# A change to a kernel

A Trainium2 kernel in raw Bass. Each change is traced through the code before it is run; then its result is given, and at the end why.

## The inputs

From the reference program:

~~~python
kernel_name = 'mk_recurrent_d1_jaxref_r8_d65e1a'
~~~

The reference program's inputs, by name, type and shape:

~~~text
L0_attn_x: float32 [4, 512, 128]
L0_attn_Wq: float32 [128, 4096]
L0_attn_Wk: float32 [128, 4096]
L0_attn_Wv: float32 [128, 4096]
L0_attn_Wo: float32 [4096, 128]
L0_attn_bo: float32 [128]
L0_ffn_wqkv: float32 [2, 128, 1536]
L0_ffn_q_scale: float32 [2, 64]
L0_ffn_k_scale: float32 [2, 64]
L0_ffn_wo: float32 [2, 512, 128]
L0_ffn_ln_g: float32 [2, 128]
L0_ffn_ln_b: float32 [2, 128]
L0_ffn_w1: float32 [2, 128, 682]
L0_ffn_b1: float32 [2, 682]
L0_ffn_w2: float32 [2, 341, 128]
L0_ffn_b2: float32 [2, 128]
~~~

## The kernel

This version passes the check below. Parts that the changes do not touch are left out, as marked.

~~~python
import concourse.bass as bass
from concourse import mybir
from contextlib import ExitStack
FP32 = mybir.dt.float32
I32 = mybir.dt.int32
ALU = mybir.AluOpType
ACT = mybir.ActivationFunctionType
AX_X = mybir.AxisListType.X
BATCH, SEQ, DIM = 4, 512, 128
TOKENS = BATCH * SEQ
P = 128
LH, LD = 64, 64
LSCALE = LD ** -0.5
LEPS = 1e-6
DEPTH, FH, FD, WIN = 2, 8, 64, 64
INNER = FH * FD
HID = int(DIM * 4 * 2 / 3)
QK_SCALE = 8.0
LN_EPS = 1e-5
NORM_FLOOR_SQ = 1e-24
MASKED = -1e30
RSQRT_GUESS = 0x5F3759DF + 1
CT = 64
CHUNKS = TOKENS // (2 * CT)
HALF = P // 2
QT = SEQ // P
UNITS = DEPTH * BATCH
HID_TILES = [(f * P, min(P, HID - f * P)) for f in range(-(-HID // P))]
LANES = 2
KEYS = WIN + P
def nth(i, per_turn, k=0):
    return i * per_turn + k + 1
# ... lines 33 to 35 left out
RSQRT_STEPS = 11
def rsqrt(nc, dve, y, x, work, stepped, before):
    steps = [lambda: nc.vector.tensor_scalar(work.bitcast(I32), x.bitcast(I32), 1, -1,
                                             ALU.logical_shift_right, ALU.bitwise_xor),
             lambda: nc.vector.tensor_scalar(y.bitcast(I32), work.bitcast(I32), RSQRT_GUESS, None, ALU.add)]
    for _ in range(3):
        steps += [lambda: nc.vector.scalar_tensor_tensor(out=work, in0=y, scalar=-0.5, in1=y,
                                                         op0=ALU.mult, op1=ALU.mult),
                  lambda: nc.vector.tensor_tensor(work, work, x, ALU.mult),
                  lambda: nc.vector.scalar_tensor_tensor(out=y, in0=work, scalar=1.5, in1=y,
                                                         op0=ALU.add, op1=ALU.mult)]
    for k, step in enumerate(steps):
        step().then_inc(stepped, 1)
        dve.wait_ge(stepped, before + k + 1)
def build(nc, x, wq, wk, wv, wo, bo, wqkv, q_scale, k_scale, fwo, ln_g, ln_b,
          w1, b1, w2, b2, rot, out):
    with ExitStack() as ctx:
        def sb(name, shape, dtype=FP32, scope=ctx):
            return scope.enter_context(nc.sbuf_tensor(name, shape, dtype))
        keep = {
            "x_tok": sb("x_tok", [P, CHUNKS, DIM]),
            "xn_t": sb("xn_t", [P, TOKENS]),
            "gate": sb("gate", [P, CHUNKS, DIM]),
            "ident": sb("ident", [P, P]),
            "lin_w": sb("lin_w", [P, 3, LH * LD]),
            "psum": ctx.enter_context(nc.psum_tensor("psum", [P, 8, 512], FP32)),
            "lin_w_in": ctx.enter_context(nc.semaphore("lin_w_in")),
        }
        with ExitStack() as scope:
            keep["res"] = sb("res", [P, BATCH, SEQ], FP32, scope)
# ... lines 66 to 68 left out
        linear_branch(nc, keep, wo, bo, out)
class GateWeights:
    W_DMAS = 2 + len(HID_TILES)
    VEC_DMAS = DEPTH * (2 + 3 + 2 * len(HID_TILES))
    VECS = 3 + 2 * len(HID_TILES)
    def __init__(self, nc, scope, wqkv, q_scale, k_scale, fwo, ln_g, ln_b, w1, b1, w2, b2, rot):
        def sb(name, shape):
            return scope.enter_context(nc.sbuf_tensor(name, shape, FP32))
        def sem(name):
            return scope.enter_context(nc.semaphore(name))
# ... lines 79 to 99 left out
    def load_first(self, sp):
        _, q_scale, k_scale, _, ln_g, ln_b, _, b1, _, b2, rot = self.dram
        self.load_layer(sp, 0, lambda name: None)
        sp.dma_start(self.rot[:, :, :, :, :].rearrange("p a b t d -> p (a b t d)"), rot).then_inc(self.tab_in, 16)
        sp.wait_ge(self.vec_zero, 1)
        for layer in range(DEPTH):
            for n, scale in enumerate((q_scale, k_scale)):
                sp.dma_start(self.qk_gain[:, layer, n, :], scale[layer].partition_broadcast(P)) \
                    .then_inc(self.vec_in, 16)
            for n, src in enumerate((ln_g, ln_b, b2)):
                sp.dma_start(self.vec[:, layer, n:n + 1], src[layer].unsqueeze(1)).then_inc(self.vec_in, 16)
            for part in range(2):
                for f, (f0, m) in enumerate(HID_TILES):
                    n = 3 + part * len(HID_TILES) + f
                    sp.dma_start(self.vec[0:m, layer, n:n + 1],
                                 b1[layer][part * HID + f0:part * HID + f0 + m].unsqueeze(1)).then_inc(self.vec_in, 16)
def normalise_input(nc, keep, x, weights):
    x_tok, xn_t, res, ident, psum = (keep[n] for n in ("x_tok", "xn_t", "res", "ident", "psum"))
    x_by_chunk = x.rearrange("b t d -> (b t) d").rearrange("(h c s) d -> h s c d", h=2, s=CT)
    with ExitStack() as ctx:
        def sb(name, shape):
            return ctx.enter_context(nc.sbuf_tensor(name, shape, FP32))
        def sem(name):
            return ctx.enter_context(nc.semaphore(name))
        xc = sb("xc", [P, CHUNKS, DIM])
        xsq = sb("xsq", [P, CHUNKS, DIM])
        stat = sb("stat", [P, 4, CHUNKS])
        x_in = sem("x_in")
# ... lines 128 to 130 left out
        turned, xn_t_ready = sem("turned"), sem("xn_t_ready")
        block = ctx.enter_context(nc.Block())
        def per_token(row):
            return stat[:, row, :].unsqueeze(2).broadcast_to([P, CHUNKS, DIM])
        @block.sync
        def _(sp):
            for h in range(2):
                sp.dma_start(x_tok[h * HALF:(h + 1) * HALF, :, :], x_by_chunk[h]).then_inc(x_in, 16)
            weights.load_first(sp)
        @block.gpsimd
        def _(pool):
            nc.gpsimd.memset(weights.vec[:, :, :], 0.0).then_inc(weights.vec_zero, 1)
            nc.gpsimd.memset(ident[:, :], 0.0).then_inc(ident_zero, 1)
            pool.wait_ge(ident_zero, 1)
            nc.gpsimd.affine_select(out=ident[:, :], in_=ident[:, :], compare_op=ALU.not_equal, fill=1.0,
                                    base=0, pattern=[[-1, P]], channel_multiplier=1).then_inc(ident_ready, 1)
        @block.vector
        def _(dve):
            dve.wait_ge(x_in, 32)
            nc.vector.reduce_sum(stat[:, 0, :], x_tok[:, :, :], AX_X).then_inc(stat_step, 1)
            dve.wait_ge(stat_step, 1)
            nc.vector.tensor_scalar(stat[:, 1, :], stat[:, 0, :], 1.0 / DIM, None, ALU.mult).then_inc(stat_step, 1)
            dve.wait_ge(stat_step, 2)
            nc.vector.tensor_tensor(xc[:, :, :], x_tok[:, :, :], per_token(1), ALU.subtract).then_inc(centred, 1)
            dve.wait_ge(squared, 1)
            nc.vector.reduce_sum(stat[:, 2, :], xsq[:, :, :], AX_X).then_inc(stat_step, 1)
            dve.wait_ge(stat_step, 3)
            nc.vector.tensor_scalar(stat[:, 3, :], stat[:, 2, :], 1.0 / DIM, LN_EPS, ALU.mult, ALU.add) \
                .then_inc(stat_step, 1)
            dve.wait_ge(stat_step, 4)
            rsqrt(nc, dve, stat[:, 0, :], stat[:, 3, :], stat[:, 1, :], rsqrt_step, 0)
            nc.vector.tensor_tensor(xc[:, :, :], xc[:, :, :], per_token(0), ALU.mult).then_inc(xn_ready, 1)
            dve.wait_ge(xn_t_ready, CHUNKS // 4)
            nc.vector.tensor_copy(xn_t[:, :], res[:, :, :].rearrange("p b t -> p (b t)"))
        @block.scalar
        def _(act):
            act.wait_ge(centred, 1)
            nc.scalar.activation(xsq[:, :, :], xc[:, :, :], ACT.Square).then_inc(squared, 1)
            flat = res[:, :, :].rearrange("p b t -> p (b t)")
            by_chunk = flat.rearrange("p (h c s) -> p c h s", h=2, s=CT)
            for g in range(CHUNKS // 4):
                act.wait_ge(turned, g + 1)
                src = psum[:, g, :].rearrange("p (c h s) -> p c h s", c=4, h=2)
                nc.scalar.activation(by_chunk[:, 4 * g:4 * g + 4], src, ACT.Copy).then_inc(xn_t_ready, 1)
        @block.tensor
        def _(pe):
            pe.wait_ge(ident_ready, 1)
            pe.wait_ge(xn_ready, 1)
            for c in range(CHUNKS):
                turn = nc.tensor.transpose(psum[:, c // 4, (c % 4) * P:(c % 4 + 1) * P], xc[:, c, :], ident[:, :])
                if c % 4 == 3:
                    turn.then_inc(turned, 1)
def gate_branch(nc, keep, weights, lin_w):
    res, gate, ident, psum = (keep[n] for n in ("res", "gate", "ident", "psum"))
    with ExitStack() as ctx:
        def sb(name, shape):
            return ctx.enter_context(nc.sbuf_tensor(name, shape, FP32))
        def sem(name):
            return ctx.enter_context(nc.semaphore(name))
# ... lines 190 to 199 left out
        v_tok = sb("v_tok", [P, LANES, QT, INNER])
# ... lines 201 to 238 left out
        silu_ready, gate_turned, gate_ready = sem("silu_ready"), sem("gate_turned"), sem("gate_ready")
        block = ctx.enter_context(nc.Block())
        NF = len(HID_TILES)
        VEC_DMAS, W_DMAS = weights.VEC_DMAS, weights.W_DMAS
        PAIRS_OF_SEQ = BATCH // LANES
        SPLIT_F = 1
        TILES = LANES * QT
        STEPS = 2 * TILES
        HH = FH // 2
        LANE_BANK = [2, 7]
        G_BANK = [0, 3, 5]
        A_BANK = [1, 4, 6]
        def slot_bank(s):
            return 3 + 2 * (s % 2)
        TURN_BANK = slot_bank(0)
# ... lines 254 to 256 left out
        def _(sp):
            for n, src in enumerate(lin_w):
                sp.dma_start(keep["lin_w"][:, n, :], src).then_inc(keep["lin_w_in"], 16)
            with sp.Fori(1, DEPTH) as layer:
                before = layer * PAIRS_OF_SEQ - 1
                last_use = {"wqkv": (qkv_ready, nth(before, TILES, TILES - 1)),
                            "fwo": (wo_ready, nth(before, LANES, LANES - 1)),
                            "w1": (hidden_ready, nth(before, LANES * NF, LANES * NF - 1)),
                            "w2": (w2_ready, nth(before, LANES, LANES - 1))}
                weights.load_layer(sp, layer, lambda name: sp.wait_ge(*last_use[name]))
# ... lines 267 to 314 left out
        def _(act):
# ... lines 316 to 355 left out
            def gelu(u, l, tiles=range(NF)):
                for f in tiles:
                    m = HID_TILES[f][1]
                    act.wait_ge(hidden_ready, nth(u, LANES * NF, l * NF + f))
                    nc.scalar.activation(ffn[l][0:m, f, :], psum[0:m, G_BANK[f], :], ACT.Gelu,
                                         bias=b1_sb[0:m, 1, f:f + 1]).then_inc(gelu_ready, 1)
            with act.Fori(0, DEPTH) as layer:
                with act.Fori(0, PAIRS_OF_SEQ) as b:
# ... lines 364 to 382 left out
                    gelu(u, 1)
            act.wait_ge(unit_done, UNITS)
            by_chunk = res[:, :, :].rearrange("p b t -> p (b t)").rearrange("p (h c s) -> p c h s", h=2, s=CT)
            chunks = v_tok[:, 0].rearrange("p b t -> p (b t)").rearrange("p (c h s) -> p c h s", h=2, s=CT)
            nc.scalar.activation(chunks, by_chunk, ACT.Silu).then_inc(silu_ready, 1)
            for g in range(CHUNKS // 4):
                act.wait_ge(gate_turned, g + 1)
                nc.scalar.activation(gate[:, 4 * g:4 * g + 4, :].rearrange("p c n -> p (c n)"), psum[:, g, :],
                                     ACT.Copy).then_inc(gate_ready, 1)
        @block.vector
        def _(dve):
            dve.wait_ge(tab_in, 16)
            dve.wait_ge(vec_in, VEC_DMAS * 16)
            dve.wait_ge(consts, 8)
            def shift_into(dst, src):
                nc.vector.tensor_copy(dst[0:HALF, :], src[0:HALF])
                nc.vector.memset(dst[HALF:P, 0:1], 0.0)
# ... lines 400 to 543 left out
        def _(pe):
            pe.wait_ge(consts, 8)
            def project(u, g):
                lane, t = g % LANES, g // LANES
                if g < LANES:
                    pe.wait_ge(h_ready, nth(u, LANES, lane))
                if g:
                    pe.wait_ge(sq_ready, nth(u, TILES, g - 1))
                    pe.wait_ge(v_ready, nth(u, TILES, g - 1))
                for n in range(3):
                    last = nc.tensor.matmul(psum[:, n, :], h_t[:, lane, t * P:(t + 1) * P],
                                            wqkv_sb[:, n * INNER:(n + 1) * INNER], start=True, stop=True)
                last.then_inc(qkv_ready, 1)
# ... lines 557 to 638 left out
            with pe.Fori(0, DEPTH) as layer:
                wait_alone(pe, wqkv_in, nth(layer, 16, 15))
                with pe.Fori(0, PAIRS_OF_SEQ) as b:
# ... lines 642 to 672 left out
                    project_hidden(u, 1)
            pe.wait_ge(silu_ready, 1)
            chunks = v_tok[:, 0].rearrange("p b (c n) -> p (b c) n", n=P)
            for c in range(CHUNKS):
                last = nc.tensor.transpose(psum[:, c // 4, (c % 4) * P:(c % 4 + 1) * P], chunks[:, c, :], ident[:, :])
                if c % 4 == 3:
                    last.then_inc(gate_turned, 1)
def linear_branch(nc, keep, wo, bo, out):
    x_tok, xn_t, gate, psum, lin_w = (keep[n] for n in ("x_tok", "xn_t", "gate", "psum", "lin_w"))
    NG = 4
    GH = LH // NG
    NT = 8
    GT = CT // NT
    Y_PIECE = LD // 4
    Y_BANK = 6
    UNITS_OF_TURN = [("k", 0), ("q", 0), ("k", 1), ("q", 1), ("k", 2), ("q", 2), ("k", 3), ("q", 3),
                     ("v", 0), ("v", 1), ("v", 2), ("v", 3)] + [("out", g) for g in range(NT)]
    SLOT_OF = {unit: n % 3 for n, unit in enumerate(UNITS_OF_TURN)}
    PER = {"k": NG, "q": NG, "v": NG, "out": NT}
    WEIGHT = {"q": 0, "k": 1, "v": 2}
    with ExitStack() as ctx:
        def sb(name, shape, dtype=FP32):
            return ctx.enter_context(nc.sbuf_tensor(name, shape, dtype))
        def sem(name):
            return ctx.enter_context(nc.semaphore(name))
        wo_sb = sb("wo_sb", [P, LD, DIM])
        bo_sb = sb("bo_sb", [P, DIM])
        eps_sb = sb("eps_sb", [P, 1])
        q_s = sb("q_s", [P, CT, LH])
        v_s = sb("v_s", [P, CT, LD + 2])
        o_s = sb("o_s", [P, LD, CT])
        k_acc = sb("k_acc", [P, GH, CT])
        k_sum = sb("k_sum", [P, CT])
        denom = sb("denom", [P, 2, 2, GT])
        recip = sb("recip", [P, 2, 2, GT])
        y_sb = sb("y_sb", [P, DIM])
        y_step = sb("y_step", [P, 2, DIM])
        wo_in, eps_ready = sem("lin_wo_in"), sem("eps_ready")
        filled = {kind: sem(f"{kind}_filled") for kind in PER}
        taken = {kind: sem(f"{kind}_taken") for kind in PER}
        tree_step, ksum_ready = sem("tree_step"), sem("ksum_ready")
        denom_ready, recip_ready = sem("denom_ready"), sem("recip_ready")
        y_filled, y_taken, y_chain = sem("y_filled"), sem("y_taken"), sem("y_chain")
        o_ready, stored = sem("o_ready"), sem("stored")
        block = ctx.enter_context(nc.Block())
        def slot(kind, g):
            first = 2 * SLOT_OF[kind, g]
            return psum[:, first:first + 2, :].rearrange("p a c -> p (a c)")
        def by_head(kind, g):
            return slot(kind, g).rearrange("p (n s) -> p n s", s=CT)
        def by_token(g):
            return slot("out", g).rearrange("p (s c) -> p s c", c=P)
        @block.sync
        def _(sp):
            rows = wo.rearrange("(i j) n -> i j n", j=LD)
            for h in range(2):
                sp.dma_start(wo_sb[h * HALF:(h + 1) * HALF, :, :], rows).then_inc(wo_in, 16)
            sp.dma_start(bo_sb[:, :], bo.partition_broadcast(P)).then_inc(wo_in, 16)
            out_by_chunk = out.rearrange("b t d -> (b t) d").rearrange("(h c s) d -> h c s d", h=2, s=CT)
            for c in range(CHUNKS):
                sp.wait_ge(o_ready, c + 1)
                for h in range(2):
                    sp.dma_start(out_by_chunk[h, c], x_tok[h * HALF:(h + 1) * HALF, c, :]).then_inc(stored, 16)
            sp.wait_ge(stored, CHUNKS * 2 * 16)
        @block.gpsimd
        def _(pool):
            nc.gpsimd.memset(eps_sb[:, :], LEPS / LSCALE).then_inc(eps_ready, 1)
            pool.wait_ge(wo_in, 3 * 16)
            def sum_heads(t):
                pool.wait_ge(taken["k"], nth(t, NG, NG - 1))
                for k, n in enumerate((8, 4, 2)):
                    nc.gpsimd.tensor_tensor(k_acc[:, 0:n, :], k_acc[:, 0:n, :], k_acc[:, n:2 * n, :], ALU.add) \
                        .then_inc(tree_step, 1)
                    pool.wait_ge(tree_step, nth(t, 4, k))
                nc.gpsimd.tensor_tensor(k_sum[:, :], k_acc[:, 0, :], k_acc[:, 1, :], ALU.add).then_inc(tree_step, 1)
                pool.wait_ge(tree_step, nth(t, 4, 3))
                if t:
                    pool.wait_ge(filled["out"], nth(t - 1, NT, NT - 1))
                nc.gpsimd.tensor_copy(v_s[:, :, LD:LD + 1], k_sum[:, :].unsqueeze(2)).then_inc(ksum_ready, 1)
            def finish(c):
                pool.wait_ge(y_taken, c + 1)
                nc.gpsimd.tensor_tensor(y_step[:, 0, :], y_sb[:, :], bo_sb[:, :], ALU.add).then_inc(y_chain, 1)
                pool.wait_ge(y_chain, nth(c, 2))
                nc.gpsimd.tensor_tensor(y_step[:, 1, :], y_step[:, 0, :], gate[:, c, :], ALU.mult).then_inc(y_chain, 1)
                pool.wait_ge(y_chain, nth(c, 2, 1))
                nc.gpsimd.tensor_tensor(x_tok[:, c, :], y_step[:, 1, :], x_tok[:, c, :], ALU.add).then_inc(o_ready, 1)
            for t in range(CHUNKS):
                sum_heads(t)
                if t:
                    finish(t - 1)
            finish(CHUNKS - 1)
        @block.scalar
        def _(act):
            act.wait_ge(eps_ready, 1)
            def take_q(t, g):
                act.wait_ge(filled["q"], nth(t, NG, g))
                nc.scalar.activation(q_s[:, :, g * GH:(g + 1) * GH], by_head("q", g).rearrange("p n s -> p s n"),
                                     ACT.Relu).then_inc(taken["q"], 1)
            def take_denominators(t, g):
                act.wait_ge(filled["out"], nth(t, NT, g))
                if g < 4 and t:
                    act.wait_ge(recip_ready, nth(t - 1, NT // 2, NT // 2 - 2 + g // 2))
                if g >= 4:
                    act.wait_ge(recip_ready, nth(t, NT // 2, g // 2 - 2))
                nc.scalar.activation(denom[:, g // 2 % 2, g % 2, :], by_token(g)[:, :, LD], ACT.Identity,
                                     bias=eps_sb[:, 0:1]).then_inc(denom_ready, 1)
            def take_y(c):
                act.wait_ge(y_filled, c + 1)
                if c:
                    act.wait_ge(o_ready, c)
                nc.scalar.activation(y_sb[:, :], psum[:, Y_BANK, 0:DIM], ACT.Copy).then_inc(y_taken, 1)
            for t in range(CHUNKS):
                for g in range(NG):
                    take_q(t, g)
                if t:
                    take_y(t - 1)
                for g in range(NT):
                    take_denominators(t, g)
            take_y(CHUNKS - 1)
        @block.vector
        def _(dve):
            def sum_k(t, g):
                dve.wait_ge(filled["k"], nth(t, NG, g))
                if g == 0:
                    if t:
                        dve.wait_ge(ksum_ready, t)
                    nc.vector.tensor_scalar(k_acc[:, :, :], by_head("k", g), 0.0, None, ALU.max).then_inc(taken["k"], 1)
                else:
                    dve.wait_ge(taken["k"], nth(t, NG, g - 1))
                    nc.vector.scalar_tensor_tensor(out=k_acc[:, :, :], in0=by_head("k", g), scalar=0.0,
                                                   in1=k_acc[:, :, :], op0=ALU.max, op1=ALU.add) \
                        .then_inc(taken["k"], 1)
            def scale_v(t, g):
                dve.wait_ge(ksum_ready, t + 1)
                dve.wait_ge(filled["v"], nth(t, NG, g))
                nc.vector.tensor_tensor(v_s[:, :, g * GH:(g + 1) * GH], by_head("v", g).rearrange("p n s -> p s n"),
                                        k_sum[:, :].unsqueeze(2).broadcast_to([P, CT, GH]),
                                        ALU.mult).then_inc(taken["v"], 1)
            def invert(t, m):
                dve.wait_ge(denom_ready, nth(t, NT, 2 * m + 1))
                nc.vector.reciprocal(recip[:, m % 2, :, :], denom[:, m % 2, :, :]).then_inc(recip_ready, 1)
                dve.wait_ge(recip_ready, nth(t, NT // 2, m))
            def take_out(t, g):
                s0 = g * GT
                if t and g == 0:
                    dve.wait_ge(y_filled, t)
                by = recip[:, g // 2 % 2, g % 2, :]
                nc.vector.tensor_tensor(o_s[:, :, s0:s0 + GT], by_token(g)[:, :, 0:LD].rearrange("p s j -> p j s"),
                                        by.unsqueeze(1).broadcast_to([P, LD, GT]), ALU.mult).then_inc(taken["out"], 1)
            for t in range(CHUNKS):
                for g in range(NG):
                    sum_k(t, g)
                for g in range(NG):
                    scale_v(t, g)
                for m in range(NT // 2):
                    invert(t, m)
                    take_out(t, 2 * m)
                    take_out(t, 2 * m + 1)
        @block.tensor
        def _(pe):
            def slot_free(kind, g, t):
                place = UNITS_OF_TURN.index((kind, g))
                for back in range(1, len(UNITS_OF_TURN)):
                    before = UNITS_OF_TURN[place - back]
                    if SLOT_OF[before] == SLOT_OF[kind, g]:
                        break
                turn = t if place >= back else t - 1
                if turn >= 0:
                    pe.wait_ge(taken[before[0]], nth(turn, PER[before[0]], before[1]))
            def project(kind, g, t):
                slot_free(kind, g, t)
                for n in range(GH):
                    i = g * GH + n
                    for h in range(2):
                        last = nc.tensor.matmul(by_head(kind, g)[h * HALF:(h + 1) * HALF, n, :],
                                                lin_w[:, WEIGHT[kind], i * LD:(i + 1) * LD],
                                                xn_t[:, h * TOKENS // 2 + t * CT:h * TOKENS // 2 + (t + 1) * CT],
                                                start=True, stop=True)
                last.then_inc(filled[kind], 1)
            def pair_products(g, t):
                slot_free("out", g, t)
                if g == 0:
                    pe.wait_ge(taken["q"], nth(t, NG, NG - 1))
                    pe.wait_ge(taken["v"], nth(t, NG, NG - 1))
                for n in range(GT):
                    s = g * GT + n
                    for h in range(2):
                        rows = slice(h * HALF, (h + 1) * HALF)
                        last = nc.tensor.matmul(by_token(g)[rows, n, 0:LD + 1], q_s[rows, s, :], v_s[rows, s, 0:LD + 1],
                                                start=True, stop=True)
                last.then_inc(filled["out"], 1)
            def project_out(c, piece):
                if piece == 0:
                    if c:
                        pe.wait_ge(y_taken, c)
                    else:
                        pe.wait_ge(wo_in, 3 * 16)
                    pe.wait_ge(taken["out"], nth(c, NT, NT - 1))
                for j in range(piece * Y_PIECE, (piece + 1) * Y_PIECE):
                    for h in range(2):
                        rows = slice(h * HALF, (h + 1) * HALF)
                        last = nc.tensor.matmul(psum[rows, Y_BANK, 0:DIM], o_s[rows, j, :], wo_sb[rows, j, :],
                                                start=(j == 0), stop=(j == LD - 1))
                if piece == LD // Y_PIECE - 1:
                    last.then_inc(y_filled, 1)
            pe.wait_ge(keep["lin_w_in"], 3 * 16)
            for t in range(CHUNKS):
                for kind, g in UNITS_OF_TURN[:2 * NG]:
                    project(kind, g, t)
                if t:
                    project_out(t - 1, 0)
                project("v", 0, t)
                project("v", 1, t)
                if t:
                    project_out(t - 1, 1)
                project("v", 2, t)
                project("v", 3, t)
                if t:
                    project_out(t - 1, 2)
                    project_out(t - 1, 3)
                for g in range(NT):
                    pair_products(g, t)
            for piece in range(4):
                project_out(CHUNKS - 1, piece)
def rotary_tables():
    import numpy as np
    f32 = np.float32
    half = np.arange(0, FD, 2, dtype=f32)
    inv_freq = (f32(1.0) / np.power(f32(10000.0), half / f32(FD), dtype=f32)).astype(f32)
    t = np.arange(SEQ, dtype=f32)
    freqs = t[:, None] * inv_freq[None, :]
    freqs = np.concatenate([freqs, freqs], axis=-1)
    base = (half + f32(0.4 * FD)) / f32(1.4 * FD)
    power = (t - SEQ // 2) / f32(WIN // 2)
    scale = np.power(base[None, :], power[:, None], dtype=f32)
    scale = np.concatenate([scale, scale], axis=-1)
    sign = np.where(np.arange(FD) < FD // 2, -1.0, 1.0).astype(f32)
    cos, sin = np.cos(freqs).astype(f32), np.sin(freqs).astype(f32) * sign
    q_side = scale * f32(QK_SCALE)
    tables = np.stack([np.stack([cos * q_side, cos / scale]), np.stack([sin * q_side, sin / scale])])
    tables = tables.reshape(2, 2, QT, P, FD).transpose(3, 0, 1, 2, 4)
    return np.ascontiguousarray(tables.reshape(P, -1).astype(f32))
_INS = ["L0_attn_x", "L0_attn_Wq", "L0_attn_Wk", "L0_attn_Wv", "L0_attn_Wo", "L0_attn_bo",
        "L0_ffn_wqkv", "L0_ffn_q_scale", "L0_ffn_k_scale", "L0_ffn_wo", "L0_ffn_ln_g", "L0_ffn_ln_b",
        "L0_ffn_w1", "L0_ffn_b1", "L0_ffn_w2", "L0_ffn_b2"]
def kernel(**inputs):
# ... lines 919 to 924 left out
    for name in _INS:
        a = _np.ascontiguousarray(inputs[name])
        arrays[f"in_{name}"] = a
        args.append(nc.dram_tensor(f"in_{name}", a.shape, _mybir.dt.from_np(a.dtype), kind="ExternalInput").ap())
    tables = rotary_tables()
    arrays["rotary"] = tables
    args.append(nc.dram_tensor("rotary", tables.shape, _mybir.dt.float32, kind="ExternalInput").ap())
    args.append(nc.dram_tensor("out_0", (BATCH, SEQ, DIM), _mybir.dt.float32, kind="ExternalOutput").ap())
# ... lines 933 to 936 left out
~~~

## The check

Each version is built for the chip and then run in the instruction-level simulator with its race detector on. The run must end, and the outputs must be finite and agree with the reference within bounds. A version can fail by a data race, a semaphore race, a deadlock, NaN or inf, wrong values, a read of memory that it has not written, or a refusal by the build. The simulator fills memory that was never written with NaN and refuses most reads of bytes that still belong to an earlier tile.

## Change 1, to the kernel above

~~~diff
--- before.py
+++ after.py
@@ -23,6 +23,10 @@
 CT = 64
 CHUNKS = TOKENS // (2 * CT)
 HALF = P // 2
+TURNS = TOKENS // (4 * CT)
+WT = 2 * CT
+NO = 16
+GT = CT // NO
 QT = SEQ // P
 UNITS = DEPTH * BATCH
 HID_TILES = [(f * P, min(P, HID - f * P)) for f in range(-(-HID // P))]
@@ -53,8 +57,7 @@
         def sb(name, shape, dtype=FP32, scope=ctx):
             return scope.enter_context(nc.sbuf_tensor(name, shape, dtype))
         keep = {
-            "x_tok": sb("x_tok", [P, CHUNKS, DIM]),
-            "xn_t": sb("xn_t", [P, TOKENS]),
+            "xn_t": sb("xn_t", [P, TURNS, 2, WT]),
             "gate": sb("gate", [P, CHUNKS, DIM]),
             "ident": sb("ident", [P, P]),
             "lin_w": sb("lin_w", [P, 3, LH * LD]),
@@ -66,7 +69,7 @@
             weights = GateWeights(nc, scope, wqkv, q_scale, k_scale, fwo, ln_g, ln_b, w1, b1, w2, b2, rot)
             normalise_input(nc, keep, x, weights)
             gate_branch(nc, keep, weights, (wq, wk, wv))
-        linear_branch(nc, keep, wo, bo, out)
+        linear_branch(nc, keep, x, wo, bo, out)
 class GateWeights:
     W_DMAS = 2 + len(HID_TILES)
     VEC_DMAS = DEPTH * (2 + 3 + 2 * len(HID_TILES))
@@ -114,13 +117,14 @@
                     sp.dma_start(self.vec[0:m, layer, n:n + 1],
                                  b1[layer][part * HID + f0:part * HID + f0 + m].unsqueeze(1)).then_inc(self.vec_in, 16)
 def normalise_input(nc, keep, x, weights):
-    x_tok, xn_t, res, ident, psum = (keep[n] for n in ("x_tok", "xn_t", "res", "ident", "psum"))
-    x_by_chunk = x.rearrange("b t d -> (b t) d").rearrange("(h c s) d -> h s c d", h=2, s=CT)
+    xn_t, res, ident, psum = (keep[n] for n in ("xn_t", "res", "ident", "psum"))
+    x_by_chunk = x.rearrange("b t d -> (b t) d").rearrange("(c p) d -> p c d", p=P)
     with ExitStack() as ctx:
         def sb(name, shape):
             return ctx.enter_context(nc.sbuf_tensor(name, shape, FP32))
         def sem(name):
             return ctx.enter_context(nc.semaphore(name))
+        x_tok = sb("x_tok", [P, CHUNKS, DIM])
         xc = sb("xc", [P, CHUNKS, DIM])
         xsq = sb("xsq", [P, CHUNKS, DIM])
         stat = sb("stat", [P, 4, CHUNKS])
@@ -135,7 +139,8 @@
         @block.sync
         def _(sp):
             for h in range(2):
-                sp.dma_start(x_tok[h * HALF:(h + 1) * HALF, :, :], x_by_chunk[h]).then_inc(x_in, 16)
+                sp.dma_start(x_tok[h * HALF:(h + 1) * HALF, :, :], x_by_chunk[h * HALF:(h + 1) * HALF]) \
+                    .then_inc(x_in, 16)
             weights.load_first(sp)
         @block.gpsimd
         def _(pool):
@@ -161,17 +166,17 @@
             rsqrt(nc, dve, stat[:, 0, :], stat[:, 3, :], stat[:, 1, :], rsqrt_step, 0)
             nc.vector.tensor_tensor(xc[:, :, :], xc[:, :, :], per_token(0), ALU.mult).then_inc(xn_ready, 1)
             dve.wait_ge(xn_t_ready, CHUNKS // 4)
-            nc.vector.tensor_copy(xn_t[:, :], res[:, :, :].rearrange("p b t -> p (b t)"))
+            by_half = res[:, :, :].rearrange("p b t -> p (b t)").rearrange("p (c g h s) -> p h c g s", c=TURNS, h=2, s=GT)
+            for h in range(2):
+                nc.vector.tensor_copy(xn_t[:, :, h, :].rearrange("p c (g s) -> p c g s", s=GT), by_half[:, h])
         @block.scalar
         def _(act):
             act.wait_ge(centred, 1)
             nc.scalar.activation(xsq[:, :, :], xc[:, :, :], ACT.Square).then_inc(squared, 1)
             flat = res[:, :, :].rearrange("p b t -> p (b t)")
-            by_chunk = flat.rearrange("p (h c s) -> p c h s", h=2, s=CT)
             for g in range(CHUNKS // 4):
                 act.wait_ge(turned, g + 1)
-                src = psum[:, g, :].rearrange("p (c h s) -> p c h s", c=4, h=2)
-                nc.scalar.activation(by_chunk[:, 4 * g:4 * g + 4], src, ACT.Copy).then_inc(xn_t_ready, 1)
+                nc.scalar.activation(flat[:, g * 4 * P:(g + 1) * 4 * P], psum[:, g, :], ACT.Copy).then_inc(xn_t_ready, 1)
         @block.tensor
         def _(pe):
             pe.wait_ge(ident_ready, 1)
@@ -382,9 +387,7 @@
                     gelu(u, 0, range(SPLIT_F, NF))
                     gelu(u, 1)
             act.wait_ge(unit_done, UNITS)
-            by_chunk = res[:, :, :].rearrange("p b t -> p (b t)").rearrange("p (h c s) -> p c h s", h=2, s=CT)
-            chunks = v_tok[:, 0].rearrange("p b t -> p (b t)").rearrange("p (c h s) -> p c h s", h=2, s=CT)
-            nc.scalar.activation(chunks, by_chunk, ACT.Silu).then_inc(silu_ready, 1)
+            nc.scalar.activation(v_tok[:, 0], res[:, :, :], ACT.Silu).then_inc(silu_ready, 1)
             for g in range(CHUNKS // 4):
                 act.wait_ge(gate_turned, g + 1)
                 nc.scalar.activation(gate[:, 4 * g:4 * g + 4, :].rearrange("p c n -> p (c n)"), psum[:, g, :],
@@ -677,19 +680,24 @@
                 last = nc.tensor.transpose(psum[:, c // 4, (c % 4) * P:(c % 4 + 1) * P], chunks[:, c, :], ident[:, :])
                 if c % 4 == 3:
                     last.then_inc(gate_turned, 1)
-def linear_branch(nc, keep, wo, bo, out):
-    x_tok, xn_t, gate, psum, lin_w = (keep[n] for n in ("x_tok", "xn_t", "gate", "psum", "lin_w"))
-    NG = 4
+def linear_branch(nc, keep, x, wo, bo, out):
+    xn_t, gate, psum, lin_w = (keep[n] for n in ("xn_t", "gate", "psum", "lin_w"))
+    NG = 8
     GH = LH // NG
-    NT = 8
-    GT = CT // NT
-    Y_PIECE = LD // 4
+    NP = NG // 2
+    Y_PIECES = 4
+    Y_PIECE = LD // Y_PIECES
     Y_BANK = 6
-    UNITS_OF_TURN = [("k", 0), ("q", 0), ("k", 1), ("q", 1), ("k", 2), ("q", 2), ("k", 3), ("q", 3),
-                     ("v", 0), ("v", 1), ("v", 2), ("v", 3)] + [("out", g) for g in range(NT)]
-    SLOT_OF = {unit: n % 3 for n, unit in enumerate(UNITS_OF_TURN)}
-    PER = {"k": NG, "q": NG, "v": NG, "out": NT}
-    WEIGHT = {"q": 0, "k": 1, "v": 2}
+    UNITS_OF_TURN = []
+    for n in range(NG):
+        UNITS_OF_TURN += [("out", 2 * n), ("out", 2 * n + 1), ("k", n) if n < NP else ("late_k", n - NP)]
+    UNITS_OF_TURN += [("q", g) for g in range(NG)] + [("v", g) for g in range(NG)]
+    SLOTS = 3
+    PER = {"k": NP, "late_k": NG - NP, "q": NG, "v": NG, "out": NO}
+    WEIGHT = {"q": 0, "k": 1, "late_k": 1, "v": 2}
+    def done(kind, t, g):
+        turn = t - 1 if kind == "out" else t
+        return turn * PER[kind] + g + 1
     with ExitStack() as ctx:
         def sb(name, shape, dtype=FP32):
             return ctx.enter_context(nc.sbuf_tensor(name, shape, dtype))
@@ -698,168 +706,213 @@
         wo_sb = sb("wo_sb", [P, LD, DIM])
         bo_sb = sb("bo_sb", [P, DIM])
         eps_sb = sb("eps_sb", [P, 1])
-        q_s = sb("q_s", [P, CT, LH])
-        v_s = sb("v_s", [P, CT, LD + 2])
-        o_s = sb("o_s", [P, LD, CT])
-        k_acc = sb("k_acc", [P, GH, CT])
-        k_sum = sb("k_sum", [P, CT])
-        denom = sb("denom", [P, 2, 2, GT])
-        recip = sb("recip", [P, 2, 2, GT])
-        y_sb = sb("y_sb", [P, DIM])
-        y_step = sb("y_step", [P, 2, DIM])
-        wo_in, eps_ready = sem("lin_wo_in"), sem("eps_ready")
+        q_s = sb("q_s", [P, WT, LH])
+        v_s = sb("v_s", [P, WT, LD + 2])
+        o_s = sb("o_s", [P, LD, WT])
+        k_acc = sb("k_acc", [P, GH, WT])
+        k_sum = sb("k_sum", [P, WT])
+        denom = sb("denom", [P, 2, 2, 2, GT])
+        recip = sb("recip", [P, 2, 2, 2, GT])
+        x_back = sb("x_back", [P, 2, 2, DIM])
+        y_sb = sb("y_sb", [P, 2, DIM])
+        spent = v_s[:, 0:WT // 4, :].rearrange("p s c -> p (s c)")
+        spent_too = v_s[:, CT:CT + WT // 4, :].rearrange("p s c -> p (s c)")
+        late_acc = spent[:, 0:GH * WT].rearrange("p (n s) -> p n s", s=WT)
+        late = [part[:, 0:GH * WT].rearrange("p (n s) -> p n s", s=WT) for part in (spent[:, GH * WT:], spent_too)]
+        wo_in, x_back_in, eps_ready = sem("lin_wo_in"), sem("x_back_in"), sem("eps_ready")
         filled = {kind: sem(f"{kind}_filled") for kind in PER}
         taken = {kind: sem(f"{kind}_taken") for kind in PER}
-        tree_step, ksum_ready = sem("tree_step"), sem("ksum_ready")
+        late_added, tree_step, ksum_ready = sem("late_added"), sem("tree_step"), sem("ksum_ready")
         denom_ready, recip_ready = sem("denom_ready"), sem("recip_ready")
         y_filled, y_taken, y_chain = sem("y_filled"), sem("y_taken"), sem("y_chain")
         o_ready, stored = sem("o_ready"), sem("stored")
         block = ctx.enter_context(nc.Block())
+        def slot_of(kind, g):
+            return UNITS_OF_TURN.index((kind, g)) % SLOTS
+        def runs_in(kind, t):
+            return 1 <= t <= TURNS if kind == "out" else 0 <= t < TURNS
         def slot(kind, g):
-            first = 2 * SLOT_OF[kind, g]
+            first = 2 * slot_of(kind, g)
             return psum[:, first:first + 2, :].rearrange("p a c -> p (a c)")
         def by_head(kind, g):
-            return slot(kind, g).rearrange("p (n s) -> p n s", s=CT)
+            return slot(kind, g).rearrange("p (n s) -> p n s", s=WT)
         def by_token(g):
-            return slot("out", g).rearrange("p (s c) -> p s c", c=P)
+            return slot("out", g).rearrange("p (h s c) -> p h s c", h=2, c=P)
+        def rows_of(tensor):
+            return tensor.rearrange("b t d -> (b t) d").rearrange("(c u p) d -> c p u d", u=2, p=P)
         @block.sync
         def _(sp):
             rows = wo.rearrange("(i j) n -> i j n", j=LD)
             for h in range(2):
                 sp.dma_start(wo_sb[h * HALF:(h + 1) * HALF, :, :], rows).then_inc(wo_in, 16)
             sp.dma_start(bo_sb[:, :], bo.partition_broadcast(P)).then_inc(wo_in, 16)
-            out_by_chunk = out.rearrange("b t d -> (b t) d").rearrange("(h c s) d -> h c s d", h=2, s=CT)
-            for c in range(CHUNKS):
-                sp.wait_ge(o_ready, c + 1)
-                for h in range(2):
-                    sp.dma_start(out_by_chunk[h, c], x_tok[h * HALF:(h + 1) * HALF, c, :]).then_inc(stored, 16)
-            sp.wait_ge(stored, CHUNKS * 2 * 16)
+            for c in range(TURNS):
+                if c >= 2:
+                    sp.wait_ge(stored, (c - 1) * 16)
+                sp.dma_start(x_back[:, c % 2, :, :], rows_of(x)[c]).then_inc(x_back_in, 16)
+                if c:
+                    sp.wait_ge(o_ready, c)
+                    sp.dma_start(rows_of(out)[c - 1], x_back[:, (c - 1) % 2, :, :]).then_inc(stored, 16)
+            sp.wait_ge(o_ready, TURNS)
+            sp.dma_start(rows_of(out)[TURNS - 1], x_back[:, (TURNS - 1) % 2, :, :]).then_inc(stored, 16)
+            sp.wait_ge(stored, TURNS * 16)
         @block.gpsimd
         def _(pool):
             nc.gpsimd.memset(eps_sb[:, :], LEPS / LSCALE).then_inc(eps_ready, 1)
             pool.wait_ge(wo_in, 3 * 16)
+            def add_late(t, n):
+                if n == 0:
+                    pool.wait_ge(taken["k"], done("k", t, NP - 1))
+                pool.wait_ge(taken["late_k"], done("late_k", t, n))
+                if n:
+                    pool.wait_ge(late_added, nth(t, NP, n - 1))
+                nc.gpsimd.tensor_tensor(late_acc, late_acc, k_acc[:, :, :] if n == 0 else late[n % 2], ALU.add) \
+                    .then_inc(late_added, 1)
             def sum_heads(t):
-                pool.wait_ge(taken["k"], nth(t, NG, NG - 1))
-                for k, n in enumerate((8, 4, 2)):
-                    nc.gpsimd.tensor_tensor(k_acc[:, 0:n, :], k_acc[:, 0:n, :], k_acc[:, n:2 * n, :], ALU.add) \
+                pool.wait_ge(late_added, nth(t, NP, NP - 1))
+                for k, n in enumerate((4, 2)):
+                    nc.gpsimd.tensor_tensor(late_acc[:, 0:n, :], late_acc[:, 0:n, :], late_acc[:, n:2 * n, :], ALU.add) \
                         .then_inc(tree_step, 1)
-                    pool.wait_ge(tree_step, nth(t, 4, k))
-                nc.gpsimd.tensor_tensor(k_sum[:, :], k_acc[:, 0, :], k_acc[:, 1, :], ALU.add).then_inc(tree_step, 1)
-                pool.wait_ge(tree_step, nth(t, 4, 3))
+                    pool.wait_ge(tree_step, nth(t, 3, k))
+                nc.gpsimd.tensor_tensor(k_sum[:, :], late_acc[:, 0, :], late_acc[:, 1, :], ALU.add).then_inc(tree_step, 1)
+                pool.wait_ge(tree_step, nth(t, 3, 2))
                 if t:
-                    pool.wait_ge(filled["out"], nth(t - 1, NT, NT - 1))
+                    pool.wait_ge(filled["out"], done("out", t, NO - 1))
                 nc.gpsimd.tensor_copy(v_s[:, :, LD:LD + 1], k_sum[:, :].unsqueeze(2)).then_inc(ksum_ready, 1)
             def finish(c):
                 pool.wait_ge(y_taken, c + 1)
-                nc.gpsimd.tensor_tensor(y_step[:, 0, :], y_sb[:, :], bo_sb[:, :], ALU.add).then_inc(y_chain, 1)
+                x_now = x_back[:, c % 2, :, :]
+                bias = bo_sb[:, :].unsqueeze(1).broadcast_to([P, 2, DIM])
+                nc.gpsimd.tensor_tensor(y_sb[:, :, :], y_sb[:, :, :], bias, ALU.add).then_inc(y_chain, 1)
                 pool.wait_ge(y_chain, nth(c, 2))
-                nc.gpsimd.tensor_tensor(y_step[:, 1, :], y_step[:, 0, :], gate[:, c, :], ALU.mult).then_inc(y_chain, 1)
+                nc.gpsimd.tensor_tensor(y_sb[:, :, :], y_sb[:, :, :], gate[:, 2 * c:2 * c + 2, :], ALU.mult) \
+                    .then_inc(y_chain, 1)
                 pool.wait_ge(y_chain, nth(c, 2, 1))
-                nc.gpsimd.tensor_tensor(x_tok[:, c, :], y_step[:, 1, :], x_tok[:, c, :], ALU.add).then_inc(o_ready, 1)
-            for t in range(CHUNKS):
+                pool.wait_ge(x_back_in, (c + 1) * 16)
+                nc.gpsimd.tensor_tensor(x_now, y_sb[:, :, :], x_now, ALU.add).then_inc(o_ready, 1)
+            for t in range(TURNS):
+                for n in range(NG - NP):
+                    add_late(t, n)
                 sum_heads(t)
                 if t:
                     finish(t - 1)
-            finish(CHUNKS - 1)
+            finish(TURNS - 1)
         @block.scalar
         def _(act):
             act.wait_ge(eps_ready, 1)
+            def take_late_k(t, n):
+                act.wait_ge(filled["late_k"], done("late_k", t, n))
+                if n == 0 and t:
+                    act.wait_ge(filled["out"], done("out", t, NO // 2 - 1))
+                if n == 3:
+                    act.wait_ge(late_added, nth(t, NP, 1))
+                nc.scalar.activation(late_acc if n == 0 else late[n % 2], by_head("late_k", n), ACT.Relu) \
+                    .then_inc(taken["late_k"], 1)
             def take_q(t, g):
-                act.wait_ge(filled["q"], nth(t, NG, g))
+                if g == 0 and t:
+                    act.wait_ge(filled["out"], done("out", t, NO - 1))
+                act.wait_ge(filled["q"], done("q", t, g))
                 nc.scalar.activation(q_s[:, :, g * GH:(g + 1) * GH], by_head("q", g).rearrange("p n s -> p s n"),
                                      ACT.Relu).then_inc(taken["q"], 1)
             def take_denominators(t, g):
-                act.wait_ge(filled["out"], nth(t, NT, g))
-                if g < 4 and t:
-                    act.wait_ge(recip_ready, nth(t - 1, NT // 2, NT // 2 - 2 + g // 2))
-                if g >= 4:
-                    act.wait_ge(recip_ready, nth(t, NT // 2, g // 2 - 2))
-                nc.scalar.activation(denom[:, g // 2 % 2, g % 2, :], by_token(g)[:, :, LD], ACT.Identity,
+                act.wait_ge(filled["out"], done("out", t, g))
+                pair = (t - 1) * NO // 2 + g // 2
+                if pair >= 2:
+                    act.wait_ge(recip_ready, pair - 1)
+                nc.scalar.activation(denom[:, pair % 2, g % 2], by_token(g)[:, :, :, LD], ACT.Identity,
                                      bias=eps_sb[:, 0:1]).then_inc(denom_ready, 1)
             def take_y(c):
                 act.wait_ge(y_filled, c + 1)
                 if c:
                     act.wait_ge(o_ready, c)
-                nc.scalar.activation(y_sb[:, :], psum[:, Y_BANK, 0:DIM], ACT.Copy).then_inc(y_taken, 1)
-            for t in range(CHUNKS):
-                for g in range(NG):
-                    take_q(t, g)
+                nc.scalar.activation(y_sb[:, :, :], psum[:, Y_BANK:Y_BANK + 2, 0:DIM], ACT.Copy).then_inc(y_taken, 1)
+            for t in range(TURNS + 1):
+                for n in range(NG):
+                    if t:
+                        take_denominators(t, 2 * n)
+                        take_denominators(t, 2 * n + 1)
+                    if n >= NP and t < TURNS:
+                        take_late_k(t, n - NP)
+                if t < TURNS:
+                    for g in range(NG):
+                        take_q(t, g)
                 if t:
                     take_y(t - 1)
-                for g in range(NT):
-                    take_denominators(t, g)
-            take_y(CHUNKS - 1)
         @block.vector
         def _(dve):
-            def sum_k(t, g):
-                dve.wait_ge(filled["k"], nth(t, NG, g))
-                if g == 0:
+            def sum_k(t, n):
+                dve.wait_ge(filled["k"], done("k", t, n))
+                if n == 0:
                     if t:
-                        dve.wait_ge(ksum_ready, t)
-                    nc.vector.tensor_scalar(k_acc[:, :, :], by_head("k", g), 0.0, None, ALU.max).then_inc(taken["k"], 1)
+                        dve.wait_ge(late_added, nth(t - 1, NP, 0))
+                    nc.vector.tensor_scalar(k_acc[:, :, :], by_head("k", n), 0.0, None, ALU.max).then_inc(taken["k"], 1)
                 else:
-                    dve.wait_ge(taken["k"], nth(t, NG, g - 1))
-                    nc.vector.scalar_tensor_tensor(out=k_acc[:, :, :], in0=by_head("k", g), scalar=0.0,
+                    dve.wait_ge(taken["k"], done("k", t, n - 1))
+                    nc.vector.scalar_tensor_tensor(out=k_acc[:, :, :], in0=by_head("k", n), scalar=0.0,
                                                    in1=k_acc[:, :, :], op0=ALU.max, op1=ALU.add) \
                         .then_inc(taken["k"], 1)
             def scale_v(t, g):
                 dve.wait_ge(ksum_ready, t + 1)
-                dve.wait_ge(filled["v"], nth(t, NG, g))
+                dve.wait_ge(filled["v"], done("v", t, g))
                 nc.vector.tensor_tensor(v_s[:, :, g * GH:(g + 1) * GH], by_head("v", g).rearrange("p n s -> p s n"),
-                                        k_sum[:, :].unsqueeze(2).broadcast_to([P, CT, GH]),
+                                        k_sum[:, :].unsqueeze(2).broadcast_to([P, WT, GH]),
                                         ALU.mult).then_inc(taken["v"], 1)
             def invert(t, m):
-                dve.wait_ge(denom_ready, nth(t, NT, 2 * m + 1))
-                nc.vector.reciprocal(recip[:, m % 2, :, :], denom[:, m % 2, :, :]).then_inc(recip_ready, 1)
-                dve.wait_ge(recip_ready, nth(t, NT // 2, m))
+                pair = (t - 1) * NO // 2 + m
+                dve.wait_ge(denom_ready, done("out", t, 2 * m + 1))
+                nc.vector.reciprocal(recip[:, pair % 2], denom[:, pair % 2]).then_inc(recip_ready, 1)
+                dve.wait_ge(recip_ready, pair + 1)
             def take_out(t, g):
-                s0 = g * GT
-                if t and g == 0:
-                    dve.wait_ge(y_filled, t)
-                by = recip[:, g // 2 % 2, g % 2, :]
-                nc.vector.tensor_tensor(o_s[:, :, s0:s0 + GT], by_token(g)[:, :, 0:LD].rearrange("p s j -> p j s"),
-                                        by.unsqueeze(1).broadcast_to([P, LD, GT]), ALU.mult).then_inc(taken["out"], 1)
-            for t in range(CHUNKS):
-                for g in range(NG):
-                    sum_k(t, g)
-                for g in range(NG):
-                    scale_v(t, g)
-                for m in range(NT // 2):
-                    invert(t, m)
-                    take_out(t, 2 * m)
-                    take_out(t, 2 * m + 1)
+                if t > 1 and g == 0:
+                    dve.wait_ge(y_filled, t - 1)
+                pair = (t - 1) * NO // 2 + g // 2
+                by = recip[:, pair % 2, g % 2].unsqueeze(1).broadcast_to([P, LD, 2, GT])
+                to = o_s[:, :, g * 2 * GT:(g + 1) * 2 * GT].rearrange("p j (h s) -> p j h s", h=2)
+                nc.vector.tensor_tensor(to, by_token(g)[:, :, :, 0:LD].rearrange("p h s j -> p j h s"), by,
+                                        ALU.mult).then_inc(taken["out"], 1)
+            for t in range(TURNS + 1):
+                for n in range(NG):
+                    if t:
+                        invert(t, n)
+                        take_out(t, 2 * n)
+                        take_out(t, 2 * n + 1)
+                    if n < NP and t < TURNS:
+                        sum_k(t, n)
+                if t < TURNS:
+                    for g in range(NG):
+                        scale_v(t, g)
         @block.tensor
         def _(pe):
             def slot_free(kind, g, t):
                 place = UNITS_OF_TURN.index((kind, g))
-                for back in range(1, len(UNITS_OF_TURN)):
-                    before = UNITS_OF_TURN[place - back]
-                    if SLOT_OF[before] == SLOT_OF[kind, g]:
-                        break
-                turn = t if place >= back else t - 1
-                if turn >= 0:
-                    pe.wait_ge(taken[before[0]], nth(turn, PER[before[0]], before[1]))
+                for back in range(1, 3 * len(UNITS_OF_TURN)):
+                    turn = t + (place - back) // len(UNITS_OF_TURN)
+                    before, b = UNITS_OF_TURN[(place - back) % len(UNITS_OF_TURN)]
+                    if runs_in(before, turn) and slot_of(before, b) == slot_of(kind, g):
+                        pe.wait_ge(taken[before], done(before, turn, b))
+                        return
             def project(kind, g, t):
                 slot_free(kind, g, t)
+                first = NP * GH if kind == "late_k" else 0
                 for n in range(GH):
-                    i = g * GH + n
+                    i = first + g * GH + n
                     for h in range(2):
                         last = nc.tensor.matmul(by_head(kind, g)[h * HALF:(h + 1) * HALF, n, :],
-                                                lin_w[:, WEIGHT[kind], i * LD:(i + 1) * LD],
-                                                xn_t[:, h * TOKENS // 2 + t * CT:h * TOKENS // 2 + (t + 1) * CT],
+                                                lin_w[:, WEIGHT[kind], i * LD:(i + 1) * LD], xn_t[:, t, h, :],
                                                 start=True, stop=True)
                 last.then_inc(filled[kind], 1)
             def pair_products(g, t):
                 slot_free("out", g, t)
                 if g == 0:
-                    pe.wait_ge(taken["q"], nth(t, NG, NG - 1))
-                    pe.wait_ge(taken["v"], nth(t, NG, NG - 1))
+                    pe.wait_ge(taken["q"], done("q", t - 1, NG - 1))
+                    pe.wait_ge(taken["v"], done("v", t - 1, NG - 1))
                 for n in range(GT):
-                    s = g * GT + n
                     for h in range(2):
-                        rows = slice(h * HALF, (h + 1) * HALF)
-                        last = nc.tensor.matmul(by_token(g)[rows, n, 0:LD + 1], q_s[rows, s, :], v_s[rows, s, 0:LD + 1],
-                                                start=True, stop=True)
+                        for u in range(2):
+                            rows = slice(h * HALF, (h + 1) * HALF)
+                            s = u * CT + g * GT + n
+                            last = nc.tensor.matmul(by_token(g)[u * HALF:(u + 1) * HALF, h, n, 0:LD + 1],
+                                                    q_s[rows, s, :], v_s[rows, s, 0:LD + 1], start=True, stop=True)
                 last.then_inc(filled["out"], 1)
             def project_out(c, piece):
                 if piece == 0:
@@ -867,33 +920,32 @@
                         pe.wait_ge(y_taken, c)
                     else:
                         pe.wait_ge(wo_in, 3 * 16)
-                    pe.wait_ge(taken["out"], nth(c, NT, NT - 1))
+                    pe.wait_ge(taken["out"], done("out", c + 1, NO - 1))
                 for j in range(piece * Y_PIECE, (piece + 1) * Y_PIECE):
-                    for h in range(2):
-                        rows = slice(h * HALF, (h + 1) * HALF)
-                        last = nc.tensor.matmul(psum[rows, Y_BANK, 0:DIM], o_s[rows, j, :], wo_sb[rows, j, :],
+                    for u in range(2):
+                        rows = slice(u * HALF, (u + 1) * HALF)
+                        last = nc.tensor.matmul(psum[:, Y_BANK + u, 0:DIM], o_s[rows, j, :], wo_sb[rows, j, :],
                                                 start=(j == 0), stop=(j == LD - 1))
-                if piece == LD // Y_PIECE - 1:
+                if piece == Y_PIECES - 1:
                     last.then_inc(y_filled, 1)
             pe.wait_ge(keep["lin_w_in"], 3 * 16)
-            for t in range(CHUNKS):
-                for kind, g in UNITS_OF_TURN[:2 * NG]:
-                    project(kind, g, t)
-                if t:
-                    project_out(t - 1, 0)
-                project("v", 0, t)
-                project("v", 1, t)
-                if t:
-                    project_out(t - 1, 1)
-                project("v", 2, t)
-                project("v", 3, t)
-                if t:
-                    project_out(t - 1, 2)
-                    project_out(t - 1, 3)
-                for g in range(NT):
-                    pair_products(g, t)
-            for piece in range(4):
-                project_out(CHUNKS - 1, piece)
+            for t in range(TURNS + 1):
+                for n in range(NG):
+                    if t:
+                        pair_products(2 * n, t)
+                        pair_products(2 * n + 1, t)
+                    if t < TURNS:
+                        project(*(("k", n) if n < NP else ("late_k", n - NP)), t)
+                after = {("q", 1): 0, ("q", 5): 1, ("v", 1): 2, ("v", 5): 3} if t else {}
+                if t < TURNS:
+                    for kind in ("q", "v"):
+                        for g in range(NG):
+                            project(kind, g, t)
+                            if (kind, g) in after:
+                                project_out(t - 1, after[kind, g])
+                else:
+                    for piece in range(Y_PIECES):
+                        project_out(t - 1, piece)
 def rotary_tables():
     import numpy as np
     f32 = np.float32
~~~

### Trace

1. The hunks in order.
   - Constants: TURNS=2048/256=8, WT=128, NO=16, GT=4.
   - `keep`: x_tok leaves, xn_t becomes [P,8,2,128]. `linear_branch` now gets x.
   - normalise_input: x_tok is local, tokens in natural order, two vector copies fill xn_t.
   - gate_branch: `Silu` goes straight from res into v_tok[:,0].
   - linear_branch tables: NG=8, GH=8, NP=4, kind late_k, `done`, 40 units per turn.
   - Buffers: q_s, v_s, o_s doubled, late_acc/late laid inside v_s, x_back and y_sb changed, semaphores x_back_in and late_added.
   - The sync, gpsimd, scalar, vector and tensor streams are rewritten. Y uses banks 6 and 7.

2. Space. Kept: 8192+8192+512+49152=66048 bytes. Linear: wo_sb 32768, q_s 32768, v_s 33792, o_s 32768, k_acc 4096, x_back 2048, y_sb 1024, bo_sb 512, k_sum 512, denom and recip 256, eps_sb 4, which is 140548. The total 206596 is below the roughly 212992 usable bytes by about 6 KiB, so it fits.

3. Do token layouts agree? `"p (c g h s) -> p h c g s"` gives g=32, so xn_t[c,h,4g+s] is token 256c+8g+4h+s. pair_products reads s=64u+4g+n, which is token 256c+128u+8g+4h+n. take_out puts it at o_s column 8g+4h+n in partition half u. project_out writes token 128u+p of the turn to bank 6+u. gate[:,2c+u,:], x_back and `"(c u p) d -> c p u d"` all use 256c+128u+p. v_tok[:,0] and res are both [128,4,512]. The values line up.

4. Do different row tiles meet in a PSUM bank? In pair_products rows follow h, and by_token's h picks the first or second bank of the slot; u picks the output partitions. In project_out rows follow u, and so does the bank. No pair of row tiles shares a bank. Slots use banks 0..5, Y uses 6 and 7, so this closes.

5. Slots at turn edges. Unit ("out",0) is place 0, slot 0; the last unit ("v",7) is place 39, also slot 0. `slot_free` walks back through `runs_in` units, so out 0 of t=1 waits taken["v"]>=8. At t=0, k 1 (place 5, slot 2) waits k 0 (place 2), giving taken["k"]>=1. At t=8 only out units run, out 2 (place 3) waiting on out 0. ACT's denominator read is ordered before DVE's read by denom_ready, and before slot reuse through taken["out"].

6. Is v_s still in use when late_acc lands in it? late_acc and late[0] cover floats 0..2047 of tokens 0..31; late[1] covers 1024 floats from token 64. Products g=0..7 read tokens 0..31 and 64..95. ACT does `act.wait_ge(filled["out"], done("out", t, NO // 2 - 1))`, which for t=1 is 8. Those reads are finished. The buffers are written by Relu before `add_late` reads them. late[1] is rewritten at n=3 after `late_added, nth(t, NP, 1)`, which is the add that read it. Nothing overlaps.

7. Are the v_s rewrites safe? Pool copies k_sum into column 64 after tree_step and, for t>0, after filled["out"]>=16t. scale_v waits ksum_ready>=t+1, hence after every late_acc read. Columns 0..63 are all rewritten by eight groups, and column 65 is not read by a product. k_acc is rewritten for t=1 after late_added>=1, the add that read it. k_sum's next write follows the previous products through filled["out"], taken["late_k"] and late_added.

8. q_s, o_s, y_sb. take_q waits for the last product of t. take_out at g=0, t=2 waits y_filled>=1. take_y(c) waits y_filled>=c+1 and o_ready>=c; PE restarts banks 6 and 7 after y_taken>=c. The in-place Pool steps wait y_chain 2c+1 and 2c+2. These are ordered.

9. Deadlock? At t=1 PE can issue every out and late_k because ACT, DVE and Pool consume in the same order. sum_heads(1) precedes finish(0), so v units of t=1 can drain while project_out(0) runs. take_y(1) needs o_ready>=1 from finish(0), already behind sum_heads(1). At t=8 no k is expected. No cycle is visible.

10. Sync stores on `stored`. At c=2 `sp.wait_ge(stored, (c - 1) * 16)` asks 16 when one store has been issued. At c=3 it asks 32 with two issued; at c=7, 96 with six. Each asks for every increment issued so far, so it is unambiguous, and reuse of an x_back half is ordered after its store.

11. Loads on `x_back_in`: does the same hold? At c=0 the queue issues the load into x_back[:,0] with +16, and `if c:` is false. At c=1 `c >= 2` is false, so the load into x_back[:,1] is issued at once, also +16 on x_back_in. Only afterwards comes `sp.wait_ge(o_ready, c)`. Both loads are in flight with nothing between them. Pool's finish(0) does `pool.wait_ge(x_back_in, (c + 1) * 16)`, which is 16, while 32 increments are possible.

12. Does queue order rescue it? The Trainium skill, in DMA: Bandwidth & Descriptors, says completion is not FIFO per issuing engine, and that when two DMAs in flight share one semaphore the later one's early engine completions can fill the count for the earlier one. So 16 can be met by parts of load 1 with load 0 not landed. finish(0) then reads x_back[:,0] in its last add.

13. Does another wait order load 0 before load 1, or before finish(0)? wo_in covers the other three DMAs; y_taken descends from compute that does not touch x_back. Nothing else waits on x_back_in. A middle trip: load 2 is issued after stored>=16, which follows finish(0); finish(1) asks for 32. The last trip, finish(7), asks for 128, which is all of them. Trip 0 is ambiguous.

14. The printed passing streams give a contrast: x_in is awaited at 32, vec_in at VEC_DMAS*16, wo_in at 48, each the complete count. Partial-count waiting on concurrent loads is new here.

15. Remaining operands. The (h s) pair of `to`, of the PSUM view (512 = 4*128) and of recip each has a uniform step. Pool touches only SBUF. The moved x_tok is written by two DMAs, awaited at 32, before its first read.

16. Weighing: arithmetic, banks, slots, space and aliasing hold. The single fault is x_back_in, whose first intermediate wait can be met by increments of either of two unordered loads. In real timing the loads probably land long before finish(0), so values would likely be right. A detector that judges by ordering should report the semaphore before anything else. The residual doubt is whether it treats one queue's DMAs as ordered. The forecast is a semaphore race.

Verdict before the run: it fails with a semaphore race (chance of passing: 24 in 100).

### Result

The version failed with a semaphore race.

~~~text
SemaphoreRace: Pool (I-2376) waits for semaphore $166 x_back_in >= 16, which can be met by SP (I-2294) (incremented it to 16) and also by SP (I-2295) (incremented it to 32): on hardware the wait may pass after either.
~~~

## Trying a fix

Steps 11 to 13 found this fault: Pool (I-2376) is finish(0) waiting for 16, and SP (I-2294) and SP (I-2295) are loads 0 and 1 on $166 x_back_in. A repair must order each load's increments after the earlier loads' increments.

~~~diff
--- before.py
+++ after.py
@@ -750,4 +750,6 @@
                 if c >= 2:
                     sp.wait_ge(stored, (c - 1) * 16)
+                if c:
+                    sp.wait_ge(x_back_in, c * 16)
                 sp.dma_start(x_back[:, c % 2, :, :], rows_of(x)[c]).then_inc(x_back_in, 16)
                 if c:
~~~

Before load c, SP waits for c * 16, the total of all loads issued so far, so its own wait is unambiguous. The increments of load c+1 then follow those that finish(c) counts. No buffer or count changes, and a load completes without Pool, so no cycle arises. The stored waits already ask for complete totals. The main remaining risk is a second fault that the first report hid in the rewritten streams. Chance of passing: 87 in 100.

The patched version passed the check.

The run confirms that the patch cures the race, though the patched version was not run on a chip. The patch gives up one overlap: two loads can no longer be in flight together, although they fill different halves of `x_back`. The sentence that a repair must order each load's increments after the earlier loads' increments is too strict. A semaphore for each half of `x_back`, with finish(c) waiting on its own half for `(c // 2 + 1) * 16`, would do as well and keep the overlap, since load c+2 is issued only after the store that follows finish(c). The check reported no other fault.

## Why change 1 failed

For a wait for at least a count, an increment that it did not count is harmless when it is ordered after the wait, or after the increments that the wait counted. The load's line gave neither order. The Trainium skill's page DMA: Bandwidth & Descriptors, as step 12 cites it, is where the missing order between two DMAs comes from. Before the change, `x_tok` was loaded once by two DMAs, both awaited at 32, and stayed in place.

A chip could be harmed: the last Pool add could read `x_back[:, 0]` before all of load 0 lands. The long compute before finish(0) makes this unlikely in time, but nothing orders it; not run.

The trace in hindsight. Steps 11 to 13 decided it. Recounted, trip 0 is ambiguous, since finish(0) asks for 16 while load 1 can bring the total to 32; finish(7) asks for all 128. Step 14's "Partial-count waiting on concurrent loads is new here" rests partly on left-out lines, since the `load_layer` body is not printed. The result settles step 16's doubt for these two loads: the checker does not take their increments on `x_back_in` as ordered by the queue. The patched version leaves the space, slot, bank and aliasing code unchanged and passes, which agrees with steps 2 to 10 in the simulator only.

To carry over. When several DMAs raise one semaphore, list for each wait every DMA that can be issued before it passes; if their increments on that semaphore exceed the awaited count and nothing orders the extra ones after the counted ones, the wait does not show which transfer has landed.
